# Graph network with sorted edge aggregation, layer norm and gated hop mixing

A Trainium2 kernel in raw Bass, and a series of changes to it. Each change is traced through the code, then its result is given.

The kernel sorts the edges by digit, gathers and sums messages over them, and runs three dense phases, `d1`, `d2` and `d3`, over units of 512 nodes. In a dense phase each engine that takes part calls `in_step` with a list of offsets and stages: at step s it runs each listed stage, in list order, on unit s minus the offset. SBUF buffers are indexed by `t.slot` (four slots) or `t.par` (two), and PSUM is used as eight banks of 512 fp32 columns. In these phases the engines are ordered by semaphores, most of whose counts grow by a fixed number per unit. `d3` transposes two aggregated inputs, multiplies them by the gate weights on PE, scales and gates the products, adds a residual and normalises.

## The inputs

The reference program's inputs, by name, type and shape:

~~~text
x: float32 [50000, 128]
src: int32 [25000]
dst: int32 [25000]
edge_weight: float32 [25000]
L0_gnn_W_enc: float32 [128, 128]
L0_gnn_b_enc: float32 [128]
L0_gnn_Wm1: float32 [2, 128, 256]
L0_gnn_bm1: float32 [2, 128]
L0_gnn_Wm2: float32 [2, 128, 128]
L0_gnn_bm2: float32 [2, 128]
L0_gnn_Wu: float32 [2, 128, 256]
L0_gnn_bu: float32 [2, 128]
L0_gnn_gamma: float32 [2, 128]
L0_gnn_beta: float32 [2, 128]
L0_gnn_W_out: float32 [128, 128]
L0_gnn_b_out: float32 [128]
L1_gnn_W0: float32 [128, 64]
L1_gnn_b0: float32 [64]
L1_gnn_W1: float32 [128, 64]
L1_gnn_b1: float32 [64]
L1_gnn_fc0: float32 [64, 1]
L1_gnn_bf0: float32 [1]
L1_gnn_fc1: float32 [64, 1]
L1_gnn_bf1: float32 [1]
~~~

## The kernel

This version passes the check below. Parts that the changes do not touch are left out, as marked.

~~~python
from contextlib import ExitStack
import concourse.bass as bass
from concourse import mybir
F32 = mybir.dt.float32
BF16 = mybir.dt.bfloat16
I32 = mybir.dt.int32
ALU = mybir.AluOpType
ACT = mybir.ActivationFunctionType
AX = mybir.AxisListType
P = 128
D = 128
W = D + 1
EPS = 1e-5
BATCH = 7
SKIP = 1 << 17
DIGIT = 256
QUAD = 4
RING = 4
def graph_kernel(nc, x, src, dst, edge_weight, W_enc, b_enc, Wm1, bm1, Wm2, bm2, Wu, bu, gamma, beta,
                 W_out, b_out, W0, b0, W1, b1, fc0, bf0, fc1, bf1, out):
    N = x.shape[0]
    E = src.shape[0]
    T = -(-E // (P * 2 * BATCH)) * 2 * BATCH
    IT = T // (2 * BATCH)
    FULL = E // T
    REST = E - FULL * T
    HEAD = N + 1
    TAIL = HEAD + P
    ZROWS = 16
    TR = -(-(TAIL + P) // (P * ZROWS)) * P * ZROWS
    ZDMAS = TR // (P * ZROWS)
    ROWS = QUAD * P
    UNITS = -(-N // ROWS)
    LAST = N - ROWS
    assert T < DIGIT and N < DIGIT * DIGIT
    with ExitStack() as ctx:
        def sb(name, shape, dt=F32):
            return ctx.enter_context(nc.sbuf_tensor(name, shape, dt))
        def sem(name):
            return ctx.enter_context(nc.semaphore(name))
        def dram(name, shape):
            return nc.dram_tensor(name, shape, F32, kind="Internal").ap()
# ... lines 43 to 48 left out
        by_src = dram("by_src", [P * T, 4])
        ident = sb("ident", [P, P])
        ones = sb("ones", [P, P])
        before = sb("before", [P, P])
        upto = sb("upto", [P, P])
        ident_b = sb("ident_b", [P, P], BF16)
        ones_b = sb("ones_b", [P, P], BF16)
        before_b = sb("before_b", [P, P], BF16)
        notbefore_b = sb("notbefore_b", [P, P], BF16)
        digits_i = sb("digits_i", [P, DIGIT], I32)
        digits_b = sb("digits_b", [P, DIGIT], BF16)
        part_i = sb("part_i", [P, 1], I32)
        head_row = sb("head_row", [P, 1])
        tail_row = sb("tail_row", [P, 1])
        eps = sb("eps", [P, 1])
        zeros = sb("zeros", [P, ZROWS * W])
        nat = sb("nat", [P, 12, D])
        wT = sb("wT", [P, 9, D])
        gates = sb("gates", [P, 2, 65])
        cols = sb("cols", [P, 7])
        rows = sb("rows", [P, 7, D])
        bfs = sb("bfs", [P, 2])
        resid = sb("resid", [P, 2, D])
        scaleL = sb("scaleL", [P, 2, D])
        colsB = sb("colsB", [P, 5, D])
        ww = sb("ww", [P, 16, D])
        bias5 = sb("bias5", [5, 2, QUAD, D])
        raw = sb("raw", [P, 2, T], I32)
        raw_w = sb("raw_w", [P, T])
        edges = sb("edges", [P, T, 4])
        keyf = sb("keyf", [P, T])
# ... lines 80 to 84 left out
            def __init__(self, name):
                self.same = sb(f"{name}_same", [P, T])
                self.gat = sb(f"{name}_gat", [P, 2, T], I32)
                self.sca = sb(f"{name}_sca", [P, T], I32)
                self.hk = sb(f"{name}_hk", [P, 2])
                self.eq = sb(f"{name}_eq", [P, 4, P])
                self.widx = sb(f"{name}_widx", [P, 2], I32)
# ... lines 92 to 104 left out
        base_b = sb("base_b", [P, 2, DIGIT], BF16)
        junk = sb("junk", [P, DIGIT])
        rank = sb("rank", [P, 2, BATCH])
        rank_i = sb("rank_i", [P, 3, BATCH], I32)
# ... lines 109 to 123 left out
        res = sb("res", [P, RING, QUAD, D])
        aT = sb("aT", [P, 2, 2, QUAD, P])
        cntT = sb("cntT", [5, 2, P])
        stats = sb("stats", [P, 2, RING, QUAD, 6])
        mv = sb("mv", [P, 2, RING, QUAD, 2])
        sd = sb("sd", [P, 2, RING, QUAD])
        rstd = sb("rstd", [P, 2, RING, QUAD])
        shift = sb("shift", [P, RING, QUAD])
        n2 = sb("n2", [P, 2, QUAD, D])
        n2T = sb("n2T", [P, 2, QUAD, P])
        vout = sb("vout", [P, RING, QUAD, D])
        dg = sb("dg", [P, RING, 4, QUAD, 2])
        yy = sb("yy", [P, RING, 2, QUAD, D])
        tt = sb("tt", [P, RING, 3, QUAD, 2])
        cfc = sb("cfc", [P, 2])
        b3f = sb("b3f", [3, 4, D])
        b3b = sb("b3b", [3, 4, D], BF16)
        b3q = sb("b3q", [3, QUAD, D], BF16)
        ps = ctx.enter_context(nc.psum_tensor("ps", [P, 8, 512], F32))
        s_load = sem("s_load")
        s_edge = sem("s_edge")
        s_fill = sem("s_fill")
        s_zero = sem("s_zero")
        s_zero2 = sem("s_zero2")
        s_c0 = sem("s_c0")
        s_const = sem("s_const")
        s_wt = sem("s_wt")
        s_wte = sem("s_wte")
        s_wd = sem("s_wd")
        s_wm = sem("s_wm")
# ... lines 154 to 157 left out
        def link(dve, ins):
            linked[0] += 1
            ins.then_inc(s_dve, 1)
            dve.wait_ge(s_dve, linked[0])
        s_waited = sem("s_waited")
        def own_wait(eng):
            eng.sem_inc(s_waited, 1)
        LOADS = 24
        def flat(v, n):
            return v.rearrange("(a n) -> a n", a=1).to_broadcast([P, n])
        class SortPass:
            def __init__(self, name):
# ... lines 170 to 186 left out
        def digits(dve, target, shift):
            link(dve, dve.tensor_copy(digit_i[:, :], edges[:, :, 0]))
            if shift:
                link(dve, dve.tensor_scalar(digit_i[:, :], digit_i[:, :], shift, None, ALU.logical_shift_right))
            else:
                link(dve, dve.tensor_scalar(digit_i[:, :], digit_i[:, :], DIGIT - 1, None, ALU.bitwise_and))
            link(dve, dve.tensor_copy(target[:, :], digit_i[:, :]))
        def make_hot(dve, target, digit, t):
            for j in range(BATCH):
                ins = dve.tensor_scalar(target[:, j, :], digits_b[:, :], digit[:, bass.ds(t + j, 1)], None,
                                        ALU.is_equal)
            return ins
        def totals_vector(dve, ph):
            with dve.Fori(0, IT) as i:
                for h in range(2):
                    dve.wait_ge(ph.used1, i * 2 + h + 1)
                    make_hot(dve, hot[:, h], digit_f, i * (2 * BATCH) + h * BATCH).then_inc(ph.hot1, 1)
        def totals_tensor(pe, ph):
            for h in range(2):
                pe.matmul(ps[:, 7, :], ones_b[:, :], zeros_b[:, :], start=(h == 0), stop=False,
                          skip_group_check=True).then_inc(ph.used1, 1)
            with pe.Fori(0, IT) as i:
                for h in range(2):
# ... lines 210 to 214 left out
            pe.matmul(counts, ones_b[:, :], zeros_b[:, 0:DIGIT], start=False, stop=False,
                      skip_group_check=True).then_inc(ph.total, 1)
        def bases_vector(dve, ph, total):
            dve.wait_ge(ph.total, 1)
# ... lines 219 to 232 left out
        def bases_tensor(pe, ph):
            pe.wait_ge(ph.based, 2)
            pe.matmul(ps[:, 7, :], ones_b[:, :], zeros_b[:, :], start=True, stop=False, skip_group_check=True)
            for k in range(2):
                pe.matmul(counts, ident_b[:, :], base_b[:, k, :], start=False, stop=False, skip_group_check=True)
        def ranks_vector(dve, ph, i, h, first, low):
# ... lines 239 to 251 left out
            if low:
# ... lines 253 to 262 left out
                dve.scalar_tensor_tensor(out=positions[:, bass.ds(t, BATCH)], in0=rank_f[:, 1, :], scalar=float(T),
                                         in1=rank_f[:, 0, :], op0=ALU.mult, op1=ALU.add).then_inc(ph.placed, 1)
            else:
                dve.tensor_copy(positions[:, bass.ds(t, BATCH)], rank[:, h, :]).then_inc(ph.placed, 1)
        def ranks_tensor(pe, ph, i, h, low):
            pe.wait_ge(ph.hot2, i * 2 + h + 1)
            for j in range(BATCH):
                pe.matmul(counts, before_b[:, :], hot[:, h, j, :], start=False, stop=False,
                          skip_group_check=True).then_inc(ph.prefix, 1)
                pe.wait_ge(ph.ranked, i * (2 * BATCH) + h * BATCH + j + 1)
                last = pe.matmul(counts, notbefore_b[:, :], hot[:, h, j, :], start=False, stop=False,
# ... lines 274 to 301 left out
        def sort_load(sp, ph, target):
            for h in range(2):
                sp.wait_ge(ph.sent[h], 16 * BATCH * IT)
            sp.dma_start(edges[:, :, :], target.rearrange("(p t) c -> p t c", t=T)).then_inc(ph.loaded, 16)
        prep_diag, prep_keys, prep_masked, prep_count = (sem("prep_diag"), sem("prep_keys"), sem("prep_masked"),
                                                         sem("prep_count"))
        def prep_vector(dve, es, turn):
            link(dve, dve.memset(es.same[:, 0:1], 0.0))
            link(dve, dve.tensor_tensor(es.same[:, 1:T], keyf[:, 0:T - 1], keyf[:, 1:T], ALU.is_equal))
            link(dve, dve.tensor_scalar(tmp1[:, :], keyf[:, :], keyf[:, 0:1], None, ALU.is_equal))
            link(dve, dve.tensor_scalar(tmp2[:, :], keyf[:, :], -1.0, head_row[:, 0:1], ALU.mult, ALU.add))
            link(dve, dve.tensor_tensor(tmp1[:, :], tmp1[:, :], tmp2[:, :], ALU.mult))
            link(dve, dve.tensor_tensor(tmp2[:, :], keyf[:, :], tmp1[:, :], ALU.add))
            link(dve, dve.scalar_tensor_tensor(out=tmp2[:, 0:T - 1], in0=es.same[:, 1:T], scalar=float(SKIP),
                                               in1=tmp2[:, 0:T - 1], op0=ALU.mult, op1=ALU.add))
            link(dve, dve.tensor_copy(tmp2[:, T - 1:T], tail_row[:, :]))
            link(dve, dve.tensor_copy(es.sca[:, :], tmp2[:, :]))
            link(dve, dve.tensor_copy(es.hk[:, 0:1], keyf[:, 0:1]))
            link(dve, dve.tensor_copy(es.hk[:, 1:2], keyf[:, T - 1:T]))
            for b in range(2):
                dve.tensor_scalar(merge_d[:, b, :], ident[:, :], es.hk[:, b:b + 1], None,
                                  ALU.mult).then_inc(prep_diag, 1)
            dve.wait_ge(prep_keys, turn + 1)
            for a in range(2):
                for b in range(2):
                    link(dve, dve.tensor_scalar(es.eq[:, 2 * a + b, :], ps[:, 6, b * P:(b + 1) * P],
                                                es.hk[:, a:a + 1], None, ALU.is_equal))
                    earlier = upto if (a, b) == (0, 1) else before
                    dve.tensor_tensor(merge_f[:, 2 * a + b, :], es.eq[:, 2 * a + b, :], earlier[:, :],
                                      ALU.mult).then_inc(prep_masked, 1)
            dve.wait_ge(prep_count, turn + 1)
            link(dve, dve.tensor_scalar(merge_w[:, :], ps[:, 6, 2 * P:2 * P + 2], 0.0, float(SKIP), ALU.is_gt, ALU.mult))
            link(dve, dve.tensor_tensor(es.widx[:, :], merge_w[:, :], es.hk[:, :], ALU.add))
        def prep_tensor(pe, es, turn):
            pe.wait_ge(prep_diag, turn * 2 + 2)
            for b in range(2):
                last = pe.matmul(ps[:, 6, b * P:(b + 1) * P], ones[:, :], merge_d[:, b, :], start=True, stop=True)
            last.then_inc(prep_keys, 1)
            pe.wait_ge(prep_masked, turn * 4 + 4)
            for b in range(2):
                for a in range(2):
                    last = pe.matmul(ps[:, 6, 2 * P + b:2 * P + b + 1], merge_f[:, 2 * a + b, :], ones[:, 0:1],
                                     start=(a == 0), stop=(a == 1))
            last.then_inc(prep_count, 1)
# ... lines 346 to 367 left out
            def gather(i, h, first):
                pool.wait_ge(ph.staged, i * 2 + h + 1)
                if not first:
                    pool.wait_ge(ph.used, i * 2 + h - 1)
                own_wait(pool)
                for g, (tab, row, c) in enumerate(ph.gathers):
                    for j in range(BATCH):
                        pool.indirect_dma_start(
                            got[:, h, g, j, 0:c], None, tab,
                            bass.IndirectOffsetOnAxis(ap=st_gat[:, h, g, j:j + 1], axis=0),
                            bounds_check=N - 1, oob_is_err=False).then_inc(ph.gat[h], 16)
            def scatter(n, h):
                pool.wait_ge(ph.summed, n + 1)
                own_wait(pool)
                for j in range(BATCH):
                    pool.indirect_dma_start(
                        ph.table, bass.IndirectOffsetOnAxis(ap=st_sca[:, h, j:j + 1], axis=0), run[:, h, j, :],
                        None, bounds_check=TR - 1, oob_is_err=False).then_inc(ph.sent[h], 16)
# ... lines 386 to 462 left out
        def stage_gather(dve, ph, i, h):
            t = i * (2 * BATCH) + h * BATCH
            dve.tensor_copy(st_gat[:, h, 0:len(ph.gathers), :],
                            ph.es.gat[:, 2 - len(ph.gathers):2, bass.ds(t, BATCH)]).then_inc(ph.staged, 1)
        def edge_vector(dve, ph):
            es = ph.es
            def stage(i, h):
                stage_gather(dve, ph, i, h)
            def batch(i, h, first, ahead):
                t = i * (2 * BATCH) + h * BATCH
                if ph.layer is not None:
# ... lines 474 to 476 left out
                    dve.tensor_tensor(pre[:, :, :], mixed, ww[:, 7 * ph.layer + 2, :].unsqueeze(1)
                                      .to_broadcast([P, BATCH, D]), ALU.add).then_inc(ph.added, 1)
                dve.wait_ge(ph.messages, i * 2 + h + 1)
                dve.wait_ge(ph.gat[h], i * (16 * ph.n) + 16 * ph.n)
# ... lines 481 to 514 left out
        def edge_sync(sp, ph):
            for h in range(2):
                sp.wait_ge(ph.sent[h], 16 * BATCH * IT)
            sp.dma_start(part[:, :, :], ph.table[HEAD:HEAD + 2 * P, :].rearrange("(a p) c -> p a c", a=2))\
              .then_inc(ph.parts, 16)
            sp.wait_ge(ph.stored, 32 * (ph.turn + 1))
        class Unit:
            def __init__(self, i, c):
                self.round = i + c // RING
                self.slot = c % RING
                self.par = c % 2
                self.u = self.round * RING + self.slot
                self.looped = not isinstance(i, int)
                self.base = LAST if not self.looped and self.u == UNITS - 1 else self.u * ROWS
            def after(self, n):
                return self.looped or self.u >= n
        def in_step(eng, stages):
            depth = max(offset for offset, _ in stages)
            first = -(-depth // RING) + 1
            rounds = UNITS // RING
            def straight(steps):
                for s in steps:
                    for offset, stage in stages:
                        if 0 <= s - offset < UNITS:
                            stage(Unit(0, s - offset))
            straight(range(first * RING))
            with eng.Fori(first, rounds) as i:
                for k in range(RING):
                    for offset, stage in stages:
                        stage(Unit(i, k - offset))
            straight(range(rounds * RING, UNITS + depth))
# ... lines 546 to 548 left out
        USES = [len(range(r, UNITS, RING)) for r in range(RING)]
        class DensePhase:
# ... lines 551 to 590 left out
            def ab_ready(self, t):
                return (t.round + 1) * 32 + self.ab_before * USES[t.slot]
            def x_ready(self, t):
                return (t.round + 1) * 16 + self.x_before * USES[t.slot]
            def res_stored(self, t):
                return t.round * 16 + 16 * (self.turn - 1) * USES[t.slot]
        d1 = DensePhase(1, (x, xin, D), (msg_sum, rin, W), n1_table, 0, False, False)
        d2 = DensePhase(2, (n1_table, hin, D), (msg_sum, rin, W), x1_table, 1, (x, xin), False)
        d3 = DensePhase(3, (hop1, hin, W), (hop2, rin, W), out, None, (x1_table, xin), True)
        def node_rows(tab, base, c):
            return tab[bass.ds(base, ROWS), 0:c].rearrange("(p j) c -> p j c", j=QUAD)
        def dense_sync(sp, ph):
            def load(t):
                if t.after(RING):
                    sp.wait_ge(ph.turned, t.u * 2 - (RING - 1) * 2)
                    if ph.gated:
                        own_wait(sp)
                        sp.wait_ge(ph.degrees, t.u - (RING - 1))
                own_wait(sp)
                for tab, tile, c in (ph.a, ph.b):
                    sp.dma_start(tile[:, t.slot, :, 0:c], node_rows(tab, t.base, c)).then_inc(s_ab[t.slot], 16)
            def load_x(t):
                if t.after(RING):
                    sp.wait_ge(ph.added, t.u - (RING - 1))
                own_wait(sp)
                tab, tile = ph.late_x
                sp.dma_start(tile[:, t.slot, :, :], node_rows(tab, t.base, D)).then_inc(s_x[t.slot], 16)
            def store(t):
                sp.wait_ge(ph.done, t.u + 1)
                if not t.looped and t.u == UNITS - 1:
                    r = (UNITS - 2) % RING
                    sp.wait_ge(s_res[r], 16 * ph.turn * USES[r])
                own_wait(sp)
                sp.dma_start(node_rows(ph.target, t.base, D), res[:, t.slot, :, :]).then_inc(s_res[t.slot], 16)
            if ph.turn == 1:
                in_step(sp, [(0, load), (7, store)])
            elif ph.turn == 2:
                in_step(sp, [(0, load), (5, load_x), (11, store)])
            else:
                in_step(sp, [(0, load), (4, load_x), (12, store)])
            for r in range(RING):
                sp.wait_ge(s_res[r], 16 * ph.turn * USES[r])
        def quad(bank):
            return ps[:, bank, :].rearrange("p (j e) -> p j e", j=QUAD)
        def turn_quad(pe, bank, tile):
            for j in range(QUAD):
                last = pe.transpose(quad(bank)[:, j, :], tile[:, j, 0:D], ident[:, :])
            return last
        def hop_bank(t, g):
            return ps[:, 2 + 2 * t.par + g, 0:65 * QUAD].rearrange("p (j c) -> p j c", j=QUAD)
        def product_bank(ph, t):
            return 3 + (t.par if ph.turn == 2 else t.slot)
        def dense_tensor(pe, ph):
            def transposes(t):
                pe.wait_ge(s_ab[t.slot], ph.ab_ready(t))
                if t.after(1):
                    pe.wait_ge(ph.copied, t.u * (2 if ph.gated else 3))
                turn_quad(pe, 0, ph.a[1][:, t.slot]).then_inc(ph.turned, 1)
                last = turn_quad(pe, 1, ph.b[1][:, t.slot])
                if not ph.gated:
                    last = pe.transpose(ps[0:QUAD, 2, 0:P], rin[:, t.slot, :, D], ident[:, :])
                last.then_inc(ph.turned, 1)
            def products(t):
                pe.wait_ge(ph.copied, t.u * 3 + 3)
                keep = 2 if ph.turn == 2 else RING
                if t.after(keep):
                    pe.wait_ge(ph.norm, t.u - keep + 1)
                acc = ps[:, product_bank(ph, t), :]
                for j in range(QUAD):
                    pe.matmul(acc[:, j * P:(j + 1) * P], aT[:, t.par, 0, j, :], ww[:, 7 * ph.layer + 3, :],
                              start=(j == 0), stop=False, skip_group_check=True)
                    pe.matmul(acc[:, j * P:(j + 1) * P], aT[:, t.par, 1, j, :], ww[:, 7 * ph.layer + 5, :],
                              start=False, stop=False, skip_group_check=True)
                pe.matmul(acc, cntT[0:5, t.par, :], bias5[:, ph.layer, :, :], start=False, stop=True,
                          skip_group_check=True).then_inc(ph.mixed, 1)
            def gated_products(t):
                pe.wait_ge(ph.copied, t.u * 2 + 2)
                if t.after(2):
                    pe.wait_ge(ph.gate, t.u - 1)
                for j in range(QUAD):
                    for g in range(2):
                        last = pe.matmul(hop_bank(t, g)[:, j, :], aT[:, t.par, g, j, :], gates[:, g, :],
                                         start=True, stop=True)
                last.then_inc(ph.mixed, 1)
            def transposes2(t):
                pe.wait_ge(ph.norm, t.u + 1)
                if t.after(1):
                    pe.wait_ge(ph.copied2, t.u)
                turn_quad(pe, 5, n2[:, t.par]).then_inc(ph.turned2, 1)
            def products2(t):
                pe.wait_ge(ph.copied2, t.u + 1)
                if t.after(2):
                    pe.wait_ge(ph.added, t.u - 1)
                acc = ps[:, 6 + t.par, :]
                pe.matmul(acc, ones_b[0:3, :], b3q[:, :, :], start=True, stop=False, skip_group_check=True)
                for j in range(QUAD):
                    last = pe.matmul(acc[:, j * P:(j + 1) * P], n2T[:, t.par, j, :], ww[:, 14, :],
                                     start=False, stop=(j == QUAD - 1), skip_group_check=True)
                last.then_inc(ph.mixed2, 1)
            if ph.turn == 1:
                in_step(pe, [(0, transposes), (1, products)])
            elif ph.turn == 2:
                in_step(pe, [(0, transposes), (1, products), (4, transposes2), (5, products2)])
            else:
                in_step(pe, [(0, transposes), (1, gated_products)])
        def dense_scalar(act, ph):
            def copies(t):
                for g in range(2):
                    act.wait_ge(ph.turned, t.u * 2 + g + 1)
                    if g == 0 and t.after(2):
                        act.wait_ge(ph.mixed, t.u - 1)
                    act.activation(aT[:, t.par, g, :, :], quad(g), ACT.Copy).then_inc(ph.copied, 1)
                if not ph.gated:
                    act.activation(cntT[0:QUAD, t.par, :], ps[0:QUAD, 2, 0:P], ACT.Copy).then_inc(ph.copied, 1)
            def deviation(t):
                act.wait_ge(ph.var, t.u + 1)
                act.activation(sd[:, 0, t.slot, :], mv[:, 0, t.slot, :, 1], ACT.Sqrt,
                               bias=eps[:, 0:1]).then_inc(ph.std, 1)
            def copies2(t):
                act.wait_ge(ph.turned2, t.u + 1)
                if t.after(2):
                    act.wait_ge(ph.mixed2, t.u - 1)
                act.activation(n2T[:, t.par, :, :], quad(5), ACT.Copy).then_inc(ph.copied2, 1)
            def first_norm(t):
                if ph.turn == 1:
                    if t.after(RING):
                        act.wait_ge(s_res[t.slot], ph.res_stored(t))
                    target = res[:, t.slot]
                else:
                    if t.after(2):
                        act.wait_ge(ph.turned2, t.u - 1)
                    target = n2[:, t.par]
                act.wait_ge(ph.shifted, t.u + 1)
                for j in range(QUAD):
                    last = act.activation(target[:, j, :], quad(product_bank(ph, t))[:, j, :], ACT.Identity,
                                          bias=shift[:, t.slot, j:j + 1], scale=rstd[:, 0, t.slot, j:j + 1])
                last.then_inc(ph.norm, 1)
            def open_gates(t):
                if t.par == 0:
                    return
                act.wait_ge(ph.gate, t.u + 1)
                for slot in (t.slot - 1, t.slot):
                    act.activation(tt[:, slot, 1, :, :], tt[:, slot, 0, :, :], ACT.Sigmoid).then_inc(ph.gate_open, 1)
            def clip(t):
                act.wait_ge(ph.biased, t.u + 1)
                act.activation(yy[:, t.slot, 0], yy[:, t.slot, 1], ACT.Relu).then_inc(ph.clipped, 1)
            def deviation2(t):
                act.wait_ge(ph.var2, t.u + 1)
                act.activation(sd[:, 1, t.slot, :], mv[:, 1, t.slot, :, 1], ACT.Sqrt,
                               bias=eps[:, 0:1]).then_inc(ph.std2, 1)
            def deviations2(t):
                if t.par == 0:
                    return
                act.wait_ge(ph.var2, t.u + 1)
                for slot in (t.slot - 1, t.slot):
                    act.activation(sd[:, 1, slot, :], mv[:, 1, slot, :, 1], ACT.Sqrt,
                                   bias=eps[:, 0:1]).then_inc(ph.std2, 1)
            if ph.turn == 1:
                in_step(act, [(3, first_norm), (0, copies), (2, deviation)])
            elif ph.turn == 2:
                in_step(act, [(3, first_norm), (0, copies), (2, deviation), (4, copies2), (6, deviation2)])
            else:
                in_step(act, [(0, copies), (3, open_gates), (4, clip), (7, deviations2)])
        def dense_vector(dve, ph):
            def moments(k, t, value, s_stats, s_var):
                for j in range(QUAD):
                    last = dve.bn_stats(stats[:, k, t.slot, j, :], value[:, j, :])
                last.then_inc(s_stats, 1)
                dve.wait_ge(s_stats, t.u + 1)
                own_wait(dve)
                for j in range(QUAD):
                    last = dve.bn_aggr(mv[:, k, t.slot, j, :], stats[:, k, t.slot, j, :])
                last.then_inc(s_var, 1)
            def first_moments(t):
                dve.wait_ge(ph.mixed, t.u + 1)
                moments(0, t, quad(product_bank(ph, t)), ph.stats, ph.var)
            def first_scales(t):
                dve.wait_ge(ph.std, t.u + 1)
                dve.reciprocal(rstd[:, 0, t.slot, :], sd[:, 0, t.slot, :]).then_inc(ph.recip, 1)
                dve.wait_ge(ph.recip, t.u + 1)
                dve.scalar_tensor_tensor(out=shift[:, t.slot, :], in0=mv[:, 0, t.slot, :, 0], scalar=-1.0,
                                         in1=rstd[:, 0, t.slot, :], op0=ALU.mult, op1=ALU.mult)\
                   .then_inc(ph.shifted, 1)
            def residual(t):
                dve.wait_ge(s_x[t.slot], ph.x_ready(t))
                dve.wait_ge(ph.mixed2, t.u + 1)
                if t.after(RING):
                    dve.wait_ge(ph.done, t.u - RING + 1)
                dve.tensor_tensor(vout[:, t.slot, :, :], quad(6 + t.par), xin[:, t.slot, :, :],
                                  ALU.add).then_inc(ph.added, 1)
                dve.wait_ge(ph.added, t.u + 1)
                moments(1, t, vout[:, t.slot], ph.stats2, ph.var2)
            def last_norm(t):
                if t.after(RING):
                    dve.wait_ge(s_res[t.slot], ph.res_stored(t))
                dve.wait_ge(ph.std2, t.u + 1)
                dve.reciprocal(rstd[:, 1, t.slot, :], sd[:, 1, t.slot, :]).then_inc(ph.recip2, 1)
                dve.wait_ge(ph.recip2, t.u + 1)
                for j in range(QUAD):
                    last = dve.tensor_scalar(res[:, t.slot, j, :], vout[:, t.slot, j, :], mv[:, 1, t.slot, j, 0:1],
                                             rstd[:, 1, t.slot, j:j + 1], ALU.subtract, ALU.mult)
                last.then_inc(ph.done, 1)
            TINY = 1.1754944e-38
            def degrees(t):
                dve.wait_ge(s_ab[t.slot], ph.ab_ready(t))
                deg = dg[:, t.slot]
                for g, tile in enumerate((hin, rin)):
                    last = dve.tensor_scalar(deg[:, 0, :, g], tile[:, t.slot, :, D], TINY, None, ALU.max)
# ... lines 799 to 801 left out
                dve.wait_ge(ph.deg_chain, t.u * 2 + 2)
                dve.scalar_tensor_tensor(out=deg[:, 2], in0=deg[:, 0], scalar=TINY, in1=deg[:, 1], op0=ALU.is_gt,
                                         op1=ALU.mult).then_inc(ph.degrees, 1)
            def halves(v):
                return v.rearrange("p j (g c) -> p (j g) c", g=2)
            def each(v):
                return v.rearrange("p j g -> p (j g)").unsqueeze(2).to_broadcast([P, 2 * QUAD, 64])
            def hops(t):
                dve.wait_ge(ph.degrees, t.u + 1)
                dve.wait_ge(ph.mixed, t.u + 1)
                if t.after(RING):
                    dve.wait_ge(ph.summed, t.u - RING + 1)
                both = ps[:, 2 + 2 * t.par:4 + 2 * t.par, 0:65 * QUAD].rearrange("p g (j c) -> p g j c", j=QUAD)
                for g in range(2):
                    last = dve.tensor_tensor(yy[:, t.slot, 0, :, 64 * g:64 * (g + 1)], both[:, g, :, 0:64],
                                             dg[:, t.slot, 2, :, g].unsqueeze(2).to_broadcast([P, QUAD, 64]),
                                             ALU.mult)
                last.then_inc(ph.scaled, 1)
                dve.tensor_tensor(tt[:, t.slot, 2].rearrange("p j g -> p g j"), both[:, :, :, 64],
                                  dg[:, t.slot, 2].rearrange("p j g -> p g j"), ALU.mult)\
                   .then_inc(ph.gate_chain, 1)
                dve.wait_ge(ph.gate_chain, t.u + 1)
                dve.tensor_tensor(tt[:, t.slot, 0], tt[:, t.slot, 2],
                                  cfc[:, :].unsqueeze(1).to_broadcast([P, QUAD, 2]), ALU.add).then_inc(ph.gate, 1)
            def gate_negative(t):
                dve.wait_ge(ph.clipped, t.u + 1)
                dve.wait_ge(ph.gate_open, t.u + 1)
                dve.scalar_tensor_tensor(out=halves(yy[:, t.slot, 1]), in0=halves(yy[:, t.slot, 1]), scalar=0.0,
                                         in1=each(tt[:, t.slot, 1]), op0=ALU.min, op1=ALU.mult)\
                   .then_inc(ph.joined, 1)
            def join(t):
                dve.wait_ge(ph.joined, t.u + 1)
                dve.wait_ge(ph.added, t.u + 1)
                if t.after(RING):
                    dve.wait_ge(ph.done, t.u - RING + 1)
                dve.tensor_tensor(vout[:, t.slot], yy[:, t.slot, 0], yy[:, t.slot, 1], ALU.add)\
                   .then_inc(ph.summed, 1)
                dve.wait_ge(ph.summed, t.u + 1)
                moments(1, t, vout[:, t.slot], ph.stats2, ph.var2)
            if ph.turn == 1:
                in_step(dve, [(3, first_scales), (2, first_moments)])
            elif ph.turn == 2:
                in_step(dve, [(3, first_scales), (2, first_moments), (7, last_norm), (6, residual)])
            else:
                in_step(dve, [(6, join), (0, degrees), (2, hops), (5, gate_negative), (9, last_norm)])
        def dense_pool(pool, ph):
            def bias(t):
                pool.wait_ge(ph.scaled, t.u + 1)
                own_wait(pool)
                pool.tensor_tensor(yy[:, t.slot, 1], yy[:, t.slot, 0],
                                   rows[:, 5, :].unsqueeze(1).to_broadcast([P, QUAD, D]),
                                   ALU.add).then_inc(ph.biased, 1)
            def add_x(t):
                pool.wait_ge(s_x[t.slot], ph.x_ready(t))
                own_wait(pool)
                pool.wait_ge(ph.clipped, t.u + 1)
                own_wait(pool)
                pool.tensor_tensor(yy[:, t.slot, 0], yy[:, t.slot, 0], xin[:, t.slot], ALU.add)\
                    .then_inc(ph.added, 1)
            in_step(pool, [(3, bias), (5, add_x)])
        zeros_b = sb("zeros_b", [P, 2 * DIGIT], BF16)
        e0 = EdgePhase(0, by_dst_set, msg_sum, [(x, 0, D), (x, 1, D)], 0, low_pass)
# ... lines 864 to 867 left out
        @block.sync
        def _(sp):
            sp.wait_ge(s_fill, 4)
            for t, s in ((raw[:, 0, :], src), (raw[:, 1, :], dst), (raw_w[:, :], edge_weight)):
                sp.dma_start(t[0:FULL, :], s[0:FULL * T].rearrange("(p t) -> p t", t=T)).then_inc(s_edge, 16)
                sp.dma_start(t[FULL:FULL + 1, 0:REST], s[FULL * T:E].rearrange("(a t) -> a t", a=1))\
                  .then_inc(s_edge, 16)
            n = 0
            for t, s in ((nat[:, 0, :], W_enc), (nat[:, 9, :], W_out),
                         (nat[:, 10:12, :], Wm2.rearrange("l o k -> o l k")),
                         (nat[:, 1:5, :].rearrange("p (l a) k -> p l (a k)", l=2), Wm1.rearrange("l o k -> o l k")),
                         (nat[:, 5:9, :].rearrange("p (l a) k -> p l (a k)", l=2), Wu.rearrange("l o k -> o l k")),
                         (gates[:, 0, 0:64], W0), (gates[:, 1, 0:64], W1),
                         (cols[:, 0:1], b_enc.rearrange("(p a) -> p a", a=1)),
                         (cols[:, 1:2], gamma[0, :].rearrange("(p a) -> p a", a=1)),
                         (cols[:, 2:3], gamma[1, :].rearrange("(p a) -> p a", a=1)),
                         (cols[:, 3:4], beta[0, :].rearrange("(p a) -> p a", a=1)),
                         (cols[:, 4:5], beta[1, :].rearrange("(p a) -> p a", a=1)),
                         (cols[:, 5:6], bm2[0, :].rearrange("(p a) -> p a", a=1)),
                         (cols[:, 6:7], bm2[1, :].rearrange("(p a) -> p a", a=1)),
                         (rows[:, 0, :], flat(bm1[0, :], D)), (rows[:, 1, :], flat(bm1[1, :], D)),
                         (rows[:, 2, :], flat(bu[0, :], D)), (rows[:, 3, :], flat(bu[1, :], D)),
                         (rows[:, 4, :], flat(b_out, D)),
                         (rows[:, 5, 0:64], flat(b0, 64)), (rows[:, 5, 64:D], flat(b1, 64)),
                         (rows[:, 6, 0:64], flat(fc0.rearrange("a b -> (a b)"), 64)),
                         (rows[:, 6, 64:D], flat(fc1.rearrange("a b -> (a b)"), 64)),
                         (bfs[:, 0:1], flat(bf0, 1)), (bfs[:, 1:2], flat(bf1, 1))):
                sp.dma_start(t, s).then_inc(s_load, 16)
                n += 1
            assert n == LOADS + 1
            def zero(tab, a, signal):
                sp.dma_start(tab.rearrange("(p a j) c -> p a (j c)", p=P, j=ZROWS)[:, a, :], zeros[:, :])\
                  .then_inc(signal, 16)
# ... lines 901 to 919 left out
        def _(pool):
            pool.memset(ident[:, :], 0.0).then_inc(s_c0, 1)
            pool.memset(ones[:, :], 1.0).then_inc(s_c0, 1)
            pool.iota(digits_i[:, :], pattern=[[1, DIGIT]], base=0, channel_multiplier=0).then_inc(s_const, 1)
# ... lines 924 to 966 left out
            def product(k, pairs):
                for m, (a, b) in enumerate(pairs):
                    last = pe.matmul(ps[:, 4 + k // 4, (k % 4) * P:(k % 4 + 1) * P], a, b,
                                     start=(m == 0), stop=(m == len(pairs) - 1))
                return last
# ... lines 972 to 1000 left out
        def _(dve):
# ... lines 1002 to 1017 left out
            dve.wait_ge(s_const, 5)
            dve.tensor_copy(ident_b[:, :], ident[:, :])
            dve.tensor_copy(ones_b[:, :], ones[:, :])
            dve.tensor_copy(before_b[:, :], before[:, :])
            link(dve, dve.tensor_tensor(notbefore_b[:, :], ones[:, :], before[:, :], ALU.subtract))
            dve.tensor_copy(digits_b[:, :], digits_i[:, :])
            dve.tensor_scalar(head_row[:, :], part_i[:, :], float(HEAD), None, ALU.add)
            link(dve, dve.tensor_scalar(tail_row[:, :], part_i[:, :], float(TAIL), None, ALU.add))
            dve.wait_ge(s_load, 16 * (LOADS + 1))
            for k, c in enumerate((0, 3, 4, 5, 6)):
                dve.tensor_scalar(colsB[:, k, :], ones[:, :], cols[:, c:c + 1], None, ALU.mult)
            for k in range(2):
                dve.tensor_scalar(scaleL[:, k, :], ident[:, :], cols[:, 1 + k:2 + k], None, ALU.mult)
            dve.wait_ge(s_wte, 1)
            for l in range(2):
                last = dve.tensor_tensor(resid[:, l, :], ident[:, :], wT[:, 4 + 2 * l, :], ALU.add)
            last.then_inc(s_wd, 1)
            dve.wait_ge(s_wme, 1)
            for k, r in ((2, 0), (9, 1), (4, 2), (11, 3), (15, 4)):
                link(dve, dve.tensor_tensor(ww[:, k, :], ww[:, k, :], rows[:, r, :], ALU.add))
            for l in range(2):
                link(dve, dve.tensor_tensor(bias5[:, l, :, :], ident[0:5, 0:QUAD].unsqueeze(2)
                                            .to_broadcast([5, QUAD, D]),
                                            ww[0:5, 7 * l + 6, :].unsqueeze(1).to_broadcast([5, QUAD, D]), ALU.mult))
                link(dve, dve.scalar_tensor_tensor(
                    out=bias5[:, l, :, :], in0=ww[0:5, 7 * l + 4, :].unsqueeze(1).to_broadcast([5, QUAD, D]),
                    scalar=ident[0:5, QUAD:QUAD + 1], in1=bias5[:, l, :, :], op0=ALU.mult, op1=ALU.add))
            for g in range(2):
                half = slice(64 * g, 64 * (g + 1))
                link(dve, dve.tensor_tensor_reduce(junk[:, 0:64], gates[:, g, 0:64], rows[:, 6, half], 1.0, 0.0,
                                                   ALU.mult, ALU.add, gates[:, g, 64:65]))
                link(dve, dve.tensor_tensor_reduce(junk[:, 0:64], rows[:, 5, half], rows[:, 6, half], 1.0, 0.0,
                                                   ALU.mult, ALU.add, cfc[:, g:g + 1]))
            link(dve, dve.tensor_tensor(cfc[:, :], cfc[:, :], bfs[:, :], ALU.add))
            link(dve, dve.tensor_copy(b3f[:, 0, :], ww[0:3, 15, :]))
            for k in range(3):
                link(dve, dve.tensor_copy(b3b[:, k, :], b3f[:, k, :]))
                if k < 2:
                    link(dve, dve.tensor_tensor(b3f[:, k + 1, :], b3f[:, k, :], b3b[:, k, :], ALU.subtract))
            link(dve, dve.tensor_scalar(b3b[:, 3, :], b3b[:, 0, :], ident[0:3, 0:1], None, ALU.mult))
            for k in range(1, 3):
                link(dve, dve.scalar_tensor_tensor(out=b3b[:, 3, :], in0=b3b[:, k, :], scalar=ident[0:3, k:k + 1],
                                                   in1=b3b[:, 3, :], op0=ALU.mult, op1=ALU.add))
            link(dve, dve.tensor_copy(b3q[:, :, :], b3b[:, 3, :].unsqueeze(1).to_broadcast([3, QUAD, D])))
            dve.sem_inc(s_wdone, 1)
            link(dve, dve.tensor_copy(keyf[:, :], raw[:, 1, :]))
            prep_vector(dve, by_dst_set, 0)
            digits(dve, digit_next, 8)
            digits(dve, digit_f, 0)
            totals_vector(dve, low_pass)
            bases_vector(dve, low_pass, counts)
            edge_vector(dve, e0)
            bases_vector(dve, high_pass, next_total)
            dense_vector(dve, d1)
            dve.wait_ge(low_pass.loaded, 16)
            digits(dve, digit_f, 8)
# ... lines 1074 to 1083 left out
_INS = ["x", "src", "dst", "edge_weight", "L0_gnn_W_enc", "L0_gnn_b_enc", "L0_gnn_Wm1", "L0_gnn_bm1",
# ... lines 1085 to 1087 left out
_OUTS = [((50000, 128), "float32")]
def kernel(**inputs):
# ... lines 1090 to 1095 left out
    for name in _INS:
        a = _np.ascontiguousarray(inputs[name])
        arrays[f"in_{name}_dram"] = a
        args.append(nc.dram_tensor(f"in_{name}_dram", a.shape, _mybir.dt.from_np(a.dtype), kind="ExternalInput").ap())
    for i, (shape, dtype) in enumerate(_OUTS):
        dt = _mybir.dt.from_np(_np.dtype(dtype))
        args.append(nc.dram_tensor(f"out_{i}_dram", shape, dt, kind="ExternalOutput").ap())
# ... lines 1103 to 1107 left out
~~~

## The check

Each version is built for the chip and then run in the instruction-level simulator with its race detector on. The run must end, and the outputs must be finite and agree with the reference within bounds. A version can fail by a data race (a PSUM bank conflict among them), a semaphore race, a deadlock, NaN or inf, wrong values, a read of memory that it has not written, or a refusal by the build. The simulator fills memory that was never written with NaN and refuses most reads of bytes that still belong to an earlier tile.

## Change 1, to the kernel above

~~~diff
--- before.py
+++ after.py
@@ -811,14 +811,12 @@
                 dve.wait_ge(ph.mixed, t.u + 1)
                 if t.after(RING):
                     dve.wait_ge(ph.summed, t.u - RING + 1)
-                both = ps[:, 2 + 2 * t.par:4 + 2 * t.par, 0:65 * QUAD].rearrange("p g (j c) -> p g j c", j=QUAD)
-                for g in range(2):
-                    last = dve.tensor_tensor(yy[:, t.slot, 0, :, 64 * g:64 * (g + 1)], both[:, g, :, 0:64],
-                                             dg[:, t.slot, 2, :, g].unsqueeze(2).to_broadcast([P, QUAD, 64]),
-                                             ALU.mult)
-                last.then_inc(ph.scaled, 1)
-                dve.tensor_tensor(tt[:, t.slot, 2].rearrange("p j g -> p g j"), both[:, :, :, 64],
-                                  dg[:, t.slot, 2].rearrange("p j g -> p g j"), ALU.mult)\
+                dve.tensor_tensor(halves(yy[:, t.slot, 0]),
+                                  ps[:, product_bank(ph, t), :].rearrange("p (m c) -> p m c", c=64),
+                                  each(dg[:, t.slot, 2]), ALU.mult).then_inc(ph.scaled, 1)
+                dve.tensor_tensor(tt[:, t.slot, 2].rearrange("p j g -> p (j g)"),
+                                  ps[:, 7, t.slot * 2 * QUAD:(t.slot + 1) * 2 * QUAD],
+                                  dg[:, t.slot, 2].rearrange("p j g -> p (j g)"), ALU.mult)\
                    .then_inc(ph.gate_chain, 1)
                 dve.wait_ge(ph.gate_chain, t.u + 1)
                 dve.tensor_tensor(tt[:, t.slot, 0], tt[:, t.slot, 2],
@@ -843,7 +841,7 @@
             elif ph.turn == 2:
                 in_step(dve, [(3, first_scales), (2, first_moments), (7, last_norm), (6, residual)])
             else:
-                in_step(dve, [(6, join), (0, degrees), (2, hops), (5, gate_negative), (9, last_norm)])
+                in_step(dve, [(0, degrees), (2, hops), (9, last_norm), (5, gate_negative), (6, join)])
         def dense_pool(pool, ph):
             def bias(t):
                 pool.wait_ge(ph.scaled, t.u + 1)
~~~

The change makes `hops` read the products from `product_bank(ph, t)` and the gate sums from bank 7, and reorders the turn-3 vector stages so that `join` comes last. Two things are to be checked: whether `gated_products` writes the PSUM columns that `hops` reads, and whether every `ph.summed` count that `hops` waits for is raised by a `join` issued earlier on the vector engine.

`gated_products` writes `hop_bank(t, g)`, bank `2 + 2 * t.par + g`: banks 2 and 3 for even units, 4 and 5 for odd ones. `hops` now reads `product_bank(ph, t)`, which in turn 3 is bank `3 + t.slot`, and sums from bank 7. Unit 2 has its products in banks 2 and 3, but `hops` reads bank 5 for it.

PE starts the products of unit 3 after `pe.wait_ge(ph.gate, t.u - 1)`, a count of 2 raised by units 0 and 1, and writes banks 4 and 5. `hops` of unit 2 waits for `ph.mixed` at 3, which covers units 0 to 2 only. With both counts met, the two engines use bank 5 on all partitions, unordered. The Trainium skill's page "PSUM — Partial Sum Buffer" makes this a collision even for disjoint bytes.

The new order is a second fault: in step 6 `hops` of unit 4 awaits `ph.summed` at 1 ahead of `join` of unit 0. Unit 2 reaches `hops` in step 4, so the bank race is met first.

Verdict: it fails with a data race.

Result: the version failed with a data race.

~~~text
PsumBankConflict: PSUM bank conflict (core 0): DVE READ(ps) and the earlier PE WRITE(ps) both use PSUM bank 5, partitions 0-31, and nothing orders them: the earlier instruction is PE instruction #7288 and engine DVE is only synchronized with PE instructions through #7274. Two engines may not access one 2048-byte PSUM bank within the same 32-partition quadrant at the same time, reads included and whether or not their bytes overlap (here partitions 0-127 on PE and 0-127 on DVE): the bank is one single-ported RAM per partition and the hardware does not arbitrate. On trn2 the NEFF runs to completion and NRT reports TRAINIUM_NC_ERROR_TYPE_PSUM_COLLISION (NRT_EXEC_COMPLETED_WITH_ERR, code 1004), a colliding read can return corrupted data and a colliding Activation or DVE write is mostly dropped; measured for every pairing of a PE write, an Activation read or write and a DVE read or write in one block, clean across quadrants and across banks. Order the two with a semaphore wait, or put them on different banks. (neuron-cc's scheduler fences such pairs, in a pass concourse does not run; Tile serializes the accesses to each PSUM bank.)
[cut]
~~~

## Change 2, to the kernel above

~~~diff
--- before.py
+++ after.py
@@ -746,9 +746,9 @@
                     act.activation(sd[:, 1, slot, :], mv[:, 1, slot, :, 1], ACT.Sqrt,
                                    bias=eps[:, 0:1]).then_inc(ph.std2, 1)
             if ph.turn == 1:
-                in_step(act, [(3, first_norm), (0, copies), (2, deviation)])
+                in_step(act, [(0, copies), (2, deviation), (3, first_norm)])
             elif ph.turn == 2:
-                in_step(act, [(3, first_norm), (0, copies), (2, deviation), (4, copies2), (6, deviation2)])
+                in_step(act, [(0, copies), (3, first_norm), (2, deviation), (4, copies2), (6, deviation2)])
             else:
                 in_step(act, [(0, copies), (3, open_gates), (4, clip), (7, deviations2)])
         def dense_vector(dve, ph):
~~~

The change moves `first_norm` in the scalar engine's stage lists, to the end for turn 1 and behind `copies` for turn 2. Two things are to be checked: whether the `ph.turned` and `ph.mixed` counts that `copies` awaits can be reached without the `first_norm` now behind it, and whether `first_norm` reads its `shift` and `rstd` slots before `first_scales` rewrites them.

At step s, `copies` of unit s awaits `ph.turned` up to 2s + 2 and `ph.mixed` at s - 1. PE runs `products` of unit s - 2 in step s - 1, before `transposes` of unit s. That `products` awaits `ph.norm` at s - 5 in turn 1 (`keep` is 4) and at s - 3 in turn 2 (`keep` is 2). The scalar engine has issued `first_norm` through unit s - 4 by then, a count of s - 3. In turn 2, `copies2` needs `transposes2` behind `products` of unit s - 1, which awaits s - 2; `first_norm` of unit s - 3 still precedes `copies2` in the list.

The slots come round every four units. `products` of unit u + 4 awaits `ph.norm` of at least u + 1, so `first_norm` of unit u has read its slot. Then `ph.mixed` releases `first_moments`, `ph.var` releases `deviation`, and `ph.std` releases `first_scales` of unit u + 4. Every link is a semaphore wait that the list order leaves alone, so `shift` and `rstd` are safe.

Verdict: it passes the check.

Result: the version passed the check.

## Change 3, on top of change 2

~~~diff
--- before.py
+++ after.py
@@ -64,7 +64,7 @@
         zeros = sb("zeros", [P, ZROWS * W])
         nat = sb("nat", [P, 12, D])
         wT = sb("wT", [P, 9, D])
-        gates = sb("gates", [P, 2, 65])
+        gates = sb("gates", [P, 2, 64])
         cols = sb("cols", [P, 7])
         rows = sb("rows", [P, 7, D])
         bfs = sb("bfs", [P, 2])
@@ -135,10 +135,10 @@
         dg = sb("dg", [P, RING, 4, QUAD, 2])
         yy = sb("yy", [P, RING, 2, QUAD, D])
         tt = sb("tt", [P, RING, 3, QUAD, 2])
+        wfc = sb("wfc", [P, 2])
         cfc = sb("cfc", [P, 2])
-        b3f = sb("b3f", [3, 4, D])
-        b3b = sb("b3b", [3, 4, D], BF16)
-        b3q = sb("b3q", [3, QUAD, D], BF16)
+        b3f = sb("b3f", [1, 3, D])
+        b3b = sb("b3b", [1, 3, QUAD, D], BF16)
         ps = ctx.enter_context(nc.psum_tensor("ps", [P, 8, 512], F32))
         s_load = sem("s_load")
         s_edge = sem("s_edge")
@@ -636,8 +636,8 @@
             for j in range(QUAD):
                 last = pe.transpose(quad(bank)[:, j, :], tile[:, j, 0:D], ident[:, :])
             return last
-        def hop_bank(t, g):
-            return ps[:, 2 + 2 * t.par + g, 0:65 * QUAD].rearrange("p (j c) -> p j c", j=QUAD)
+        def gate_bank(t):
+            return (2, 7)[t.par]
         def product_bank(ph, t):
             return 3 + (t.par if ph.turn == 2 else t.slot)
         def dense_tensor(pe, ph):
@@ -669,7 +669,10 @@
                     pe.wait_ge(ph.gate, t.u - 1)
                 for j in range(QUAD):
                     for g in range(2):
-                        last = pe.matmul(hop_bank(t, g)[:, j, :], aT[:, t.par, g, j, :], gates[:, g, :],
+                        pe.matmul(ps[:, product_bank(ph, t), j * P + 64 * g:j * P + 64 * (g + 1)],
+                                  aT[:, t.par, g, j, :], gates[:, g, :], start=True, stop=True)
+                        col = 2 * j + g
+                        last = pe.matmul(ps[:, gate_bank(t), col:col + 1], aT[:, t.par, g, j, :], wfc[:, g:g + 1],
                                          start=True, stop=True)
                 last.then_inc(ph.mixed, 1)
             def transposes2(t):
@@ -682,7 +685,9 @@
                 if t.after(2):
                     pe.wait_ge(ph.added, t.u - 1)
                 acc = ps[:, 6 + t.par, :]
-                pe.matmul(acc, ones_b[0:3, :], b3q[:, :, :], start=True, stop=False, skip_group_check=True)
+                for k in range(3):
+                    pe.matmul(acc, ones_b[0:1, :], b3b[:, k, :, :], start=(k == 0), stop=False,
+                              skip_group_check=True)
                 for j in range(QUAD):
                     last = pe.matmul(acc[:, j * P:(j + 1) * P], n2T[:, t.par, j, :], ww[:, 14, :],
                                      start=False, stop=(j == QUAD - 1), skip_group_check=True)
@@ -811,14 +816,12 @@
                 dve.wait_ge(ph.mixed, t.u + 1)
                 if t.after(RING):
                     dve.wait_ge(ph.summed, t.u - RING + 1)
-                both = ps[:, 2 + 2 * t.par:4 + 2 * t.par, 0:65 * QUAD].rearrange("p g (j c) -> p g j c", j=QUAD)
-                for g in range(2):
-                    last = dve.tensor_tensor(yy[:, t.slot, 0, :, 64 * g:64 * (g + 1)], both[:, g, :, 0:64],
-                                             dg[:, t.slot, 2, :, g].unsqueeze(2).to_broadcast([P, QUAD, 64]),
-                                             ALU.mult)
-                last.then_inc(ph.scaled, 1)
-                dve.tensor_tensor(tt[:, t.slot, 2].rearrange("p j g -> p g j"), both[:, :, :, 64],
-                                  dg[:, t.slot, 2].rearrange("p j g -> p g j"), ALU.mult)\
+                dve.tensor_tensor(halves(yy[:, t.slot, 0]),
+                                  ps[:, product_bank(ph, t), :].rearrange("p (m c) -> p m c", c=64),
+                                  each(dg[:, t.slot, 2]), ALU.mult).then_inc(ph.scaled, 1)
+                dve.tensor_tensor(tt[:, t.slot, 2].rearrange("p j g -> p (j g)"),
+                                  ps[:, gate_bank(t), 0:2 * QUAD],
+                                  dg[:, t.slot, 2].rearrange("p j g -> p (j g)"), ALU.mult)\
                    .then_inc(ph.gate_chain, 1)
                 dve.wait_ge(ph.gate_chain, t.u + 1)
                 dve.tensor_tensor(tt[:, t.slot, 0], tt[:, t.slot, 2],
@@ -1044,21 +1047,16 @@
                     scalar=ident[0:5, QUAD:QUAD + 1], in1=bias5[:, l, :, :], op0=ALU.mult, op1=ALU.add))
             for g in range(2):
                 half = slice(64 * g, 64 * (g + 1))
-                link(dve, dve.tensor_tensor_reduce(junk[:, 0:64], gates[:, g, 0:64], rows[:, 6, half], 1.0, 0.0,
-                                                   ALU.mult, ALU.add, gates[:, g, 64:65]))
+                link(dve, dve.tensor_tensor_reduce(junk[:, 0:64], gates[:, g, :], rows[:, 6, half], 1.0, 0.0,
+                                                   ALU.mult, ALU.add, wfc[:, g:g + 1]))
                 link(dve, dve.tensor_tensor_reduce(junk[:, 0:64], rows[:, 5, half], rows[:, 6, half], 1.0, 0.0,
                                                    ALU.mult, ALU.add, cfc[:, g:g + 1]))
             link(dve, dve.tensor_tensor(cfc[:, :], cfc[:, :], bfs[:, :], ALU.add))
-            link(dve, dve.tensor_copy(b3f[:, 0, :], ww[0:3, 15, :]))
+            link(dve, dve.tensor_copy(b3f[:, 0, :], ww[0:1, 15, :]))
             for k in range(3):
-                link(dve, dve.tensor_copy(b3b[:, k, :], b3f[:, k, :]))
+                link(dve, dve.tensor_copy(b3b[:, k, :, :], b3f[:, k, :].unsqueeze(1).to_broadcast([1, QUAD, D])))
                 if k < 2:
-                    link(dve, dve.tensor_tensor(b3f[:, k + 1, :], b3f[:, k, :], b3b[:, k, :], ALU.subtract))
-            link(dve, dve.tensor_scalar(b3b[:, 3, :], b3b[:, 0, :], ident[0:3, 0:1], None, ALU.mult))
-            for k in range(1, 3):
-                link(dve, dve.scalar_tensor_tensor(out=b3b[:, 3, :], in0=b3b[:, k, :], scalar=ident[0:3, k:k + 1],
-                                                   in1=b3b[:, 3, :], op0=ALU.mult, op1=ALU.add))
-            link(dve, dve.tensor_copy(b3q[:, :, :], b3b[:, 3, :].unsqueeze(1).to_broadcast([3, QUAD, D])))
+                    link(dve, dve.tensor_tensor(b3f[:, k + 1, :], b3f[:, k, :], b3b[:, k, 0, :], ALU.subtract))
             dve.sem_inc(s_wdone, 1)
             link(dve, dve.tensor_copy(keyf[:, :], raw[:, 1, :]))
             prep_vector(dve, by_dst_set, 0)
~~~

The change splits the gate column of `gates` into `wfc`, moves the gated products to `product_bank` and `gate_bank`, and adds the bf16 bias parts by three one-row matmuls. Two things are to be checked: whether `ph.gate` keeps `gated_products` from overwriting banks that `hops` still reads, and whether the three `b3b` matmuls sum to the bias that `b3q` gave.

Unit u writes product bank `3 + t.slot`, banks 3 to 6, and gate bank `(2, 7)[t.par]`. Units 0 and 1 skip the wait, as no unit of the phase has used their banks. From unit 2 on PE first passes `pe.wait_ge(ph.gate, t.u - 1)`, so units 0 to u - 2 have raised `ph.gate`. `hops` raises it behind a wait on `ph.gate_chain`, whose increment rides on the gate bank's read. The gate bank's last user, unit u - 2, is therefore finished. The product bank's last user is unit u - 4, earlier still on a vector queue that the Trainium skill's page "PSUM — Partial Sum Buffer" calls strict FIFO. Unit u - 1, possibly still in `hops`, has another slot and the other parity.

`b3q` held part k on partition k, and `ones_b[0:3, :]` summed the three. That is one bias only if the rows of `ww[0:3, 15, :]` agree, which the version it starts from relies on. Now row 0 holds all parts, each remainder taken from copy 0 of `b3b`. The matmul with k = 0 starts all 512 columns and the other two add to them, giving the same sum.

Verdict: it passes the check.

Result: the version passed the check.

## Change 4, on top of change 3

~~~diff
--- before.py
+++ after.py
@@ -671,8 +671,8 @@
                     for g in range(2):
                         pe.matmul(ps[:, product_bank(ph, t), j * P + 64 * g:j * P + 64 * (g + 1)],
                                   aT[:, t.par, g, j, :], gates[:, g, :], start=True, stop=True)
-                        col = 2 * j + g
-                        last = pe.matmul(ps[:, gate_bank(t), col:col + 1], aT[:, t.par, g, j, :], wfc[:, g:g + 1],
+                        col = t.slot * 2 * QUAD + 2 * j + g
+                        last = pe.matmul(ps[:, 7, col:col + 1], aT[:, t.par, g, j, :], wfc[:, g:g + 1],
                                          start=True, stop=True)
                 last.then_inc(ph.mixed, 1)
             def transposes2(t):
@@ -880,7 +880,7 @@
                          (nat[:, 10:12, :], Wm2.rearrange("l o k -> o l k")),
                          (nat[:, 1:5, :].rearrange("p (l a) k -> p l (a k)", l=2), Wm1.rearrange("l o k -> o l k")),
                          (nat[:, 5:9, :].rearrange("p (l a) k -> p l (a k)", l=2), Wu.rearrange("l o k -> o l k")),
-                         (gates[:, 0, 0:64], W0), (gates[:, 1, 0:64], W1),
+                         (gates[:, 0, :], W0), (gates[:, 1, :], W1),
                          (cols[:, 0:1], b_enc.rearrange("(p a) -> p a", a=1)),
                          (cols[:, 1:2], gamma[0, :].rearrange("(p a) -> p a", a=1)),
                          (cols[:, 2:3], gamma[1, :].rearrange("(p a) -> p a", a=1)),
~~~

The change sends the `wfc` matmuls of `gated_products` to slot-indexed columns of bank 7 and writes the `gates` load destinations as full slices. Two things are to be checked: whether the columns that `hops` reads through `gate_bank(t)` are those written for the same unit, and whether the waits keep writes to bank 7 for one unit apart from reads of it for another.

`col = t.slot * 2 * QUAD + 2 * j + g` puts the sums of slot k into columns 8k to 8k + 7 of bank 7, for every unit. `hops` still reads `ps[:, gate_bank(t), 0:2 * QUAD]`: bank 2 for even units, bank 7 for odd ones. Unit 0 reads bank 2 although its sums lie in bank 7, and unit 1 reads columns 0 to 7 although its own are 8 to 15. Those values are wrong.

`pe.wait_ge(ph.gate, t.u - 1)` separates a unit from the one two before it, not from its neighbour. PE may write unit 2 once `ph.gate` is 1, raised by `hops` of unit 0. `hops` of unit 1 may read once `ph.mixed` is 2. Columns 16 to 23 of bank 7 are then written while columns 0 to 7 are read, on the same partitions, with no wait between the two. The Trainium skill's page "PSUM — Partial Sum Buffer" makes that a collision at disjoint columns too, and it comes before any output is compared.

Verdict: it fails with a data race.

Result: the version failed with a data race.

~~~text
PsumBankConflict: PSUM bank conflict (core 0): DVE READ(ps) and the earlier PE WRITE(ps) both use PSUM bank 7, partitions 0-31, and nothing orders them: the earlier instruction is PE instruction #7482 and engine DVE is only synchronized with PE instructions through #7470. Two engines may not access one 2048-byte PSUM bank within the same 32-partition quadrant at the same time, reads included and whether or not their bytes overlap (here partitions 0-127 on PE and 0-127 on DVE): the bank is one single-ported RAM per partition and the hardware does not arbitrate. On trn2 the NEFF runs to completion and NRT reports TRAINIUM_NC_ERROR_TYPE_PSUM_COLLISION (NRT_EXEC_COMPLETED_WITH_ERR, code 1004), a colliding read can return corrupted data and a colliding Activation or DVE write is mostly dropped; measured for every pairing of a PE write, an Activation read or write and a DVE read or write in one block, clean across quadrants and across banks. Order the two with a semaphore wait, or put them on different banks. (neuron-cc's scheduler fences such pairs, in a pass concourse does not run; Tile serializes the accesses to each PSUM bank.)
[cut]
~~~

## Change 5, on top of change 3

~~~diff
--- before.py
+++ after.py
@@ -846,7 +846,7 @@
             elif ph.turn == 2:
                 in_step(dve, [(3, first_scales), (2, first_moments), (7, last_norm), (6, residual)])
             else:
-                in_step(dve, [(6, join), (0, degrees), (2, hops), (5, gate_negative), (9, last_norm)])
+                in_step(dve, [(0, degrees), (2, hops), (9, last_norm), (5, gate_negative), (6, join)])
         def dense_pool(pool, ph):
             def bias(t):
                 pool.wait_ge(ph.scaled, t.u + 1)
@@ -880,7 +880,7 @@
                          (nat[:, 10:12, :], Wm2.rearrange("l o k -> o l k")),
                          (nat[:, 1:5, :].rearrange("p (l a) k -> p l (a k)", l=2), Wm1.rearrange("l o k -> o l k")),
                          (nat[:, 5:9, :].rearrange("p (l a) k -> p l (a k)", l=2), Wu.rearrange("l o k -> o l k")),
-                         (gates[:, 0, 0:64], W0), (gates[:, 1, 0:64], W1),
+                         (gates[:, 0, :], W0), (gates[:, 1, :], W1),
                          (cols[:, 0:1], b_enc.rearrange("(p a) -> p a", a=1)),
                          (cols[:, 1:2], gamma[0, :].rearrange("(p a) -> p a", a=1)),
                          (cols[:, 2:3], gamma[1, :].rearrange("(p a) -> p a", a=1)),
~~~

The change reorders the turn-3 vector stages to `degrees`, `hops`, `last_norm`, `gate_negative`, `join`, and writes the `gates` load destinations as full slices. Two things are to be checked: whether each `vout` slot has been read by `last_norm` before `join` rewrites it, and whether each `ph.summed` count that `hops` awaits comes from a `join` issued before it.

`join` of unit u waits for `ph.done` at u - 3 when u is 4 or more, and `last_norm` of unit u - 4 raises that count. `last_norm` has offset 9 and `join` offset 6, so `last_norm` of unit 0 is issued in step 9 and `join` of unit 4 in step 10. The `vout` slot is read before it is rewritten, in either list order. The full slices of `gates` name the same 64 columns.

`hops` has offset 2 and waits for `ph.summed` at `t.u - RING + 1` from unit 4 on. In step 6 the vector engine issues `degrees` of unit 6, then `hops` of unit 4, which awaits a count of 1. That count comes from `join` of unit 0, also in step 6, but now last in the list. The engine stops at the wait, and the instruction that would satisfy it stands behind it in the same stream. `ph.summed` stays at 0, `ph.scaled` and `ph.gate` stay at 4, and the pool and tensor engines park waiting for 5. The kernel deadlocks.

Verdict: it deadlocks.

Result: the version deadlocked.

~~~text
DeadlockException: Deadlock detected!
simulate(): machine quiescent with 43 timeline(s) still parked — deadlock:
  core 0 I-2529: parked on SemWait { wait: SyncWait { sync_type: semaphore, id: 201, ant_name: Some("d3_scaled"), wait_mode: sem_ge_imm, wait_value: Some(5), wait_reg: None }, receive_overhead_ns: 8 }
  core 0 I-3772: parked on SemWait { wait: SyncWait { sync_type: semaphore, id: 191, ant_name: Some("d3_turned"), wait_mode: sem_ge_imm, wait_value: Some(17), wait_reg: None }, receive_overhead_ns: 4 }
  core 0 I-5908: parked on DeviceAcquire { device: Engine { engine: PE, component: WAIT_STAGE }, role: OTHER, parts: DeviceParts { mask: 65535, mode: 0 } }
[cut]
~~~

## Change 6, on top of change 3

~~~diff
--- before.py
+++ after.py
@@ -751,9 +751,9 @@
                     act.activation(sd[:, 1, slot, :], mv[:, 1, slot, :, 1], ACT.Sqrt,
                                    bias=eps[:, 0:1]).then_inc(ph.std2, 1)
             if ph.turn == 1:
-                in_step(act, [(0, copies), (2, deviation), (3, first_norm)])
+                in_step(act, [(3, first_norm), (0, copies), (2, deviation)])
             elif ph.turn == 2:
-                in_step(act, [(0, copies), (3, first_norm), (2, deviation), (4, copies2), (6, deviation2)])
+                in_step(act, [(3, first_norm), (0, copies), (2, deviation), (4, copies2), (6, deviation2)])
             else:
                 in_step(act, [(0, copies), (3, open_gates), (4, clip), (7, deviations2)])
         def dense_vector(dve, ph):
@@ -880,7 +880,7 @@
                          (nat[:, 10:12, :], Wm2.rearrange("l o k -> o l k")),
                          (nat[:, 1:5, :].rearrange("p (l a) k -> p l (a k)", l=2), Wm1.rearrange("l o k -> o l k")),
                          (nat[:, 5:9, :].rearrange("p (l a) k -> p l (a k)", l=2), Wu.rearrange("l o k -> o l k")),
-                         (gates[:, 0, 0:64], W0), (gates[:, 1, 0:64], W1),
+                         (gates[:, 0, :], W0), (gates[:, 1, :], W1),
                          (cols[:, 0:1], b_enc.rearrange("(p a) -> p a", a=1)),
                          (cols[:, 1:2], gamma[0, :].rearrange("(p a) -> p a", a=1)),
                          (cols[:, 2:3], gamma[1, :].rearrange("(p a) -> p a", a=1)),
~~~

The change puts `first_norm` ahead of `copies` in the scalar engine's stage lists for turns 1 and 2, and writes the `gates` load destinations as full slices. Two things are to be checked: whether the `ph.shifted` and `ph.turned2` counts that `first_norm` awaits can be reached without the `copies` now behind it, and whether the full `gates` slices match `W0` and `W1` in shape.

At step s, `first_norm` of unit s - 3 awaits `ph.shifted` at s - 2. `first_scales` of that unit leads the vector engine's step s and needs `deviation` of unit s - 3, issued on the scalar engine in step s - 1. Its moments need `products` of unit s - 3, whose `ph.copied` count comes from `copies` in step s - 3.

In turn 2 `first_norm` also awaits `ph.turned2` at s - 4, which is `transposes2` of unit s - 5 in PE step s - 1. Ahead of it there stand `transposes` of unit s - 1 and `products` of unit s - 2. Both need `ph.copied` at 3s - 3, reached by `copies` of unit s - 2, and the latter needs `ph.norm` at s - 3, reached in step s - 1. `copies2` of unit s - 6 ran in step s - 2. In turn 1 the wait on `s_res` needs the store of unit s - 7, behind a load that awaits `ph.turned` at 2s - 6, which is `transposes` through unit s - 4. Nothing asks for `copies` of unit s.

`gates` is declared `[P, 2, 64]`, so `gates[:, 0, :]` and `gates[:, 1, :]` are the 128 by 64 regions that `0:64` named for `W0` and `W1`.

Verdict: it passes the check.

Result: the version passed the check.
